# A change to a kernel

A Trainium2 kernel in raw Bass. Each change is traced through the code before it is run; then its result is given, and at the end why.

## The inputs

From the reference program:

~~~python
kernel_name = 'mk_hybrid_d1_jaxref_r8_f02bd1'
~~~

The reference program's inputs, by name, type and shape:

~~~text
L0_attn_a_x: float32 [16, 256, 128]
L0_attn_a_fwd_in_proj_w: float32 [512, 128]
L0_attn_a_fwd_conv_w: float32 [256, 4]
L0_attn_a_fwd_conv_b: float32 [256]
L0_attn_a_fwd_x_proj_w: float32 [40, 256]
L0_attn_a_fwd_dt_proj_w: float32 [256, 8]
L0_attn_a_fwd_dt_proj_b: float32 [256]
L0_attn_a_fwd_A_log: float32 [256, 16]
L0_attn_a_fwd_D: float32 [256]
L0_attn_a_fwd_out_proj_w: float32 [128, 256]
L0_attn_a_bwd_in_proj_w: float32 [512, 128]
L0_attn_a_bwd_conv_w: float32 [256, 4]
L0_attn_a_bwd_conv_b: float32 [256]
L0_attn_a_bwd_x_proj_w: float32 [40, 256]
L0_attn_a_bwd_dt_proj_w: float32 [256, 8]
L0_attn_a_bwd_dt_proj_b: float32 [256]
L0_attn_a_bwd_A_log: float32 [256, 16]
L0_attn_a_bwd_D: float32 [256]
L0_attn_a_bwd_out_proj_w: float32 [128, 256]
L0_attn_a_ln_gamma: float32 [128]
L0_attn_a_ln_beta: float32 [128]
L0_attn_b_ln1_g: float32 [128]
L0_attn_b_ln1_b: float32 [128]
L0_attn_b_ln2_g: float32 [128]
L0_attn_b_ln2_b: float32 [128]
L0_attn_b_att_time_mix: float32 [1, 1, 128]
L0_attn_b_att_combined_mix: float32 [1, 1, 128]
L0_attn_b_time_decay: float32 [128]
L0_attn_b_time_first: float32 [128]
L0_attn_b_Wk: float32 [128, 128]
L0_attn_b_Wv: float32 [128, 128]
L0_attn_b_Wr: float32 [128, 128]
L0_attn_b_Wo: float32 [128, 128]
L0_attn_b_ffn_time_mix: float32 [1, 1, 128]
L0_attn_b_ffn_combined_mix: float32 [1, 1, 128]
L0_attn_b_Fk: float32 [512, 128]
L0_attn_b_Fv: float32 [128, 512]
L0_attn_b_Fr: float32 [128, 128]
L0_ffn_gate_weight: float32 [8, 128]
L0_ffn_ln_gamma: float32 [128]
L0_ffn_ln_beta: float32 [128]
L0_ffn_wi: float32 [8, 128, 512]
L0_ffn_wo: float32 [8, 512, 128]
L0_ffn_conf_w1: float32 [64, 128]
L0_ffn_conf_b1: float32 [64]
L0_ffn_conf_w2: float32 [1, 64]
L0_ffn_conf_b2: float32 [1]
L0_ffn_comp_w: float32 [1, 128]
L0_ffn_comp_b: float32 [1]
~~~

## The kernel

This version passes the check below. Parts that the changes do not touch are left out, as marked.

~~~python
from contextlib import ExitStack
import concourse.bass as bass
from concourse import mybir
F32 = mybir.dt.float32
BF16 = mybir.dt.bfloat16
I32 = mybir.dt.int32
ALU = mybir.AluOpType
ACT = mybir.ActivationFunctionType
AX = mybir.AxisListType
P = 128
BATCH, T, D = 16, 256, 128
NTOK = BATCH * T
TILES = NTOK // P
GROUPS = 8
TG = TILES // GROUPS
QUARTERS = 4
TQ = TILES // QUARTERS
# ... lines 18 to 23 left out
CHUNKS = BATCH // CB
# ... lines 25 to 43 left out
EXPERTS, CAP, FF = 8, 256, 512
# ... lines 45 to 50 stand in the diff
        "D_f0", "D_f1", "D_b0", "D_b1", "ffn_g", "ffn_b", "ln1_g", "ln1_b", "ln2_g", "ln2_b",
        "att_tm", "att_cm", "ffn_tm", "ffn_cm", "decay", "first", "lo_mask", "hi_mask"]
# ... lines 53 to 60 stand in the diff
        sems = {}
        def sem(name):
            if name not in sems:
                sems[name] = ctx.enter_context(nc.semaphore(name))
# ... lines 65 to 71 stand in the diff
        wo = sb("wo", [P, EXPERTS, FT, D])
        w_misc = sb("w_misc", [P, 5120])
# ... lines 74 to 93 stand in the diff
        outproj = w_misc[:, 3488:4000].rearrange("p (r h n) -> p r h n", r=2, h=HALVES)
# ... lines 95 to 98 left out
        spare = [v[:].rearrange("p a b -> p (a b)") if len(v.shape) == 3 else v[:].rearrange("p a b c -> p (a b c)")
# ... lines 100 to 110 left out
        X = [PS[:, 0:2, :], PS[:, 2:4, :]]
        CB1 = PS[:, 4, :]
        G = PS[:, 5, :]
        Y = PS[:, 6:8, :]
        yo = tokn
        def flat(ap):
# ... lines 117 to 132 stand in the diff
        rS = work[:, 3 * NTOK:4 * NTOK]
        wsq = w_misc[:, 0:640].rearrange("p (w n) -> p w n", w=5)
# ... lines 135 to 166 stand in the diff
                                     scale=col("ffn_g"), bias=col("ffn_b")).then_inc(sem(f"e{f}_dT"), 1)
            for e in range(EXPERTS):
# ... lines 169 to 172 left out
                nc.scalar.activation(hT[:, e % 2].rearrange("p i c -> p (i c)"), flat(PS[:, b:b + 2, :]),
# ... lines 174 to 220 stand in the diff
                    pe.wait_ge(sem(f"e{f}_gelu"), e - 1)
                for i in range(FT):
                    last = mm(PS[:, 4 + 2 * (e % 2) + i // 2, CAP * (i % 2):CAP * (i % 2) + CAP],
                              wi[:, e, P * i:P * i + P], dispT[:, CAP * e:CAP * e + CAP], start=True, stop=True)
                last.then_inc(sem(f"e{f}_h"), 1)
# ... lines 226 to 231 stand in the diff
                dve.wait_ge(sem(f"{name}_xm0"), g + 1)
                link(nc.vector.scalar_tensor_tensor(out=xg, in0=xT[:, 2 * g:2 * g + 2, PAD - 1:PAD - 1 + T],
                                                    scalar=prev_w, in1=xg, op0=ALU.mult, op1=ALU.add))
                nc.vector.scalar_tensor_tensor(out=xg, in0=xT[:, 2 * g:2 * g + 2, PAD + 1:PAD + 1 + T],
# ... lines 236 to 320 stand in the diff
                if g % 2 == 0:
                    pe.wait_ge(sem(ready), g // 2 + 1)
                if g >= 2:
                    pe.wait_ge(sem(f"{name}_out"), g - 1)
# ... lines 325 to 327 left out
        def act_turn(act, name, scale, bias):
            for g in range(GROUPS):
                act.wait_ge(sem(f"{name}_in"), g + 1)
                nc.scalar.activation(xT[:, 2 * g:2 * g + 2, PAD:PAD + T],
                                     PS[:, g % 2, :].rearrange("p (b t) -> p b t", b=2), ACT.Identity,
                                     scale=scale, bias=bias).then_inc(sem(f"{name}_out"), 1)
# ... lines 334 to 384 left out
                pe.wait_ge(sem("m_gfree"), number)
# ... lines 386 to 430 left out
        def act_bank(act, u, task):
# ... lines 432 to 442 left out
                    act.wait_ge(sem("m_gfree"), task_number(u, ("back", h, 1)) + 1)
                nc.scalar.activation(sz[:, v % 2, task[1], b], G, ACT.Copy).then_inc(sem("m_gfree"), 1)
            elif kind == "conv":
                nc.scalar.activation(xc[:, v % 2, task[1], b], G, ACT.Identity,
                                     bias=col(f"conv_b_{d}{task[1]}")).then_inc(sem("m_gfree"), 1)
# ... lines 448 to 450 left out
                nc.scalar.activation(raw[:, b], G[0:BC + RANK], ACT.Copy).then_inc(sem("m_gfree"), 1)
            elif kind == "dt":
                h = task[1]
                bias = col(f"dt_b_{d}{h}")
                if v >= 1 and q == 0:
                    act.wait_ge(sem("m_ysum"), STEPS * (v - 1) + STATE * h + 1)
                nc.scalar.activation(aux[h][:, b], G, ACT.Abs, bias=bias)
# ... lines 458 to 465 stand in the diff
            nc.scalar.activation(t2, t2, ACT.Silu).then_inc(sem(done), 1)
# ... lines 467 to 485 left out
            act.wait_ge(sem("m_gfree"), task_number(v - 1 + h, ("dt", h, 1)) + 1)
# ... lines 487 to 490 left out
        def dve_bank(dve, u, task):
            number = task_number(u, task)
            kind, q = task[0], task[-1]
            if kind == "back":
# ... lines 495 to 498 left out
                nc.vector.tensor_tensor(yg[:, h, block512(q)], G, sz[:, w % 2, h, block512(q)], ALU.mult).then_inc(
                    sem("m_gfree"), 1)
# ... lines 501 to 508 stand in the diff
            pool.wait_ge(sem("m_dt"), 2 * v + h + 1)
            if v >= 2:
                pool.wait_ge(sem("m_g"), task_number(v - 1, ("back", h, 1)) + 1)
            nc.gpsimd.tensor_tensor(du[:, v % 2, h], dt[:, v % 2, h], xc[:, v % 2, h], ALU.mult).then_inc(
# ... lines 513 to 515 left out
                dve.wait_ge(sem("m_gfree"), task_number(v - 1, ("xp", 1)) + 1)
# ... lines 517 to 529 left out
        def _(sp):
# ... lines 531 to 533 left out
            for dst, src in (
# ... lines 535 to 537 left out
                (xproj[:, 0], xproj_in[:, 0]), (xproj[:, 1], xproj_in[:, 1]),
# ... lines 539 to 547 stand in the diff
                sp.dma_start(x[:, TQ * q:TQ * q + TQ, :], x_dram[q]).then_inc(sem(f"x_back{q}"), 16)
            sp.wait_ge(sem("m_ysum"), STEPS * UNITS)
            for q in (2, 3):
                sp.dma_start(x[:, TQ * q:TQ * q + TQ, :], x_dram[q]).then_inc(sem(f"x_back{q}"), 16)
            sp.dma_start(wi[:], wi_in).then_inc(sem("wi_in"), 16)
# ... lines 553 to 558 left out
            for q in range(QUARTERS):
                sp.wait_ge(sem("e1_x"), q + 1)
                sp.dma_start(out_dram[q], x[:, TQ * q:TQ * q + TQ, :]).then_inc(sem("stored"), 16)
# ... lines 562 to 577 stand in the diff
                    s = STEPS * u + k
# ... lines 579 to 588 left out
                    if k in (8, 16) and u == UNITS - 1:
# ... lines 590 to 610 stand in the diff
                        pool.wait_ge(sem("b_sig"), 1)
# ... lines 612 to 625 stand in the diff
            flat_a = acols[:].rearrange("p r h n -> p (r h n)")
            nc.scalar.activation(flat_a, flat_a, ACT.Exp).then_inc(sem("a_exp"), 1)
# ... lines 628 to 673 left out
# ... lines 674 to 683 stand in the diff
            nc.scalar.activation(small[:, 3:4], small[:, 2:3], ACT.Exp, scale=-1.0)
            nc.scalar.activation(small[:, 4:5], col("first"), ACT.Exp).then_inc(sem("b_ed"), 1)
            for g in range(GROUPS):
                act.wait_ge(sem("t3_out"), g + 1)
                nc.scalar.activation(xm[:, 512 * g:512 * g + 512].rearrange("p (b t) -> p b t", b=2),
                                     xT[:, 2 * g:2 * g + 2, PAD:PAD + T], ACT.Copy,
                                     scale=col("att_tm")).then_inc(sem("b_xm0"), 1)
            for g in range(GROUPS):
# ... lines 692 to 695 left out
                nc.scalar.activation(kS[:, sl], kS[:, sl], ACT.Exp).then_inc(sem("b_exp"), 1)
            act.wait_ge(sem("b_rcopy"), GROUPS)
            nc.scalar.activation(rS, rS, ACT.Sigmoid).then_inc(sem("b_sig"), 1)
            for g in range(GROUPS):
# ... lines 700 to 706 stand in the diff
                nc.scalar.activation(xm[:, 512 * g:512 * g + 512].rearrange("p (b t) -> p b t", b=2),
                                     xT[:, 2 * g:2 * g + 2, PAD:PAD + T], ACT.Copy,
                                     scale=col("ffn_tm")).then_inc(sem("c_xm0"), 1)
# ... lines 710 to 722 left out
        def _(pe):
# ... lines 724 to 765 left out
            for g in range(GROUPS):
                pe.wait_ge(sem("b_sy"), g + 1)
                if g >= 2:
                    pe.wait_ge(sem("b_x2"), g - 1)
                for i in range(TG):
                    t0 = PAD + P * (i % 2)
                    dst = PS[:, g % 2, D * i:D * i + D]
                    mm(dst, xT[:, 2 * g + i // 2, t0:t0 + P], ident[:], start=True, stop=False)
                    last = mm(dst, kvS[:, 512 * g + P * i:512 * g + P * i + P], wsq[:, 3, :], start=False, stop=True)
                last.then_inc(sem("b_att"), 1)
            pe_turn(pe, "t4", tokn, "n4_out")
            for g in range(GROUPS):
                pe.wait_ge(sem("c_xm"), g + 1)
                if g == 0:
                    pe.wait_ge(sem("t4_out"), GROUPS)
                    pe.wait_ge(sem("b_rcopy"), GROUPS)
# ... lines 782 to 804 left out
        def _(dve):
            chain = [0]
            def link(ins):
# ... lines 808 to 820 stand in the diff
                last = nc.vector.tensor_tensor(convw[:, rev], convw[:, rev], w1, ALU.mult)
            last.then_inc(sem("m_weights"), 1)
            dve.wait_ge(sem("n0_out"), QUARTERS)
# ... lines 824 to 831 left out
            for u in range(UNITS):
# ... lines 833 to 839 left out
                for k in range(STEPS):
# ... lines 841 to 856 left out
                    nc.vector.tensor_tensor_scan(hs[:, s % 3, way], dA[s % 3][:, way], xk[:, way], 0.0,
                                                 ALU.mult, ALU.add).then_inc(sem("m_scan"), 1)
# ... lines 859 to 883 stand in the diff
                link(nc.vector.scalar_tensor_tensor(out=mix[:, 2 * i:2 * i + 1], in0=col(cm), scalar=col("lo_mask"),
# ... lines 885 to 890 left out
            for g in range(GROUPS):
                sl = slice(512 * g, 512 * g + 512)
                dve.wait_ge(sem("b_k"), g + 1)
                nc.vector.tensor_scalar(kS[:, sl], PS[:, g % 2, :], CLAMP, None, ALU.min).then_inc(sem("b_min"), 1)
                dve.wait_ge(sem("b_exp"), g + 1)
                dve.wait_ge(sem("b_v"), g + 1)
                nc.vector.tensor_tensor(kvS[:, sl], PS[:, 2 + g % 2, :], kS[:, sl], ALU.mult).then_inc(
# ... lines 898 to 904 stand in the diff
                nc.vector.tensor_tensor_scan(a3[:, sl], ed, kvS[:, sl], 0.0, ALU.mult, ALU.add)
# ... lines 906 to 915 left out
            for g in range(GROUPS):
# ... lines 917 to 924 stand in the diff
                nc.vector.tensor_tensor(k2[:, g % 2, 2:4], k2[:, g % 2, 2:4], k2[:, g % 2, 2:4],
                                        ALU.mult).then_inc(sem("b_sqv"), 1)
                dve.wait_ge(sem("b_gate"), g + 1)
                xg = x[:, TG * g:TG * g + TG, :].rearrange("p t d -> p (t d)")
                link(nc.vector.tensor_tensor(sg[:, g % 2, :], sg[:, g % 2, :], PS[:, 4, :], ALU.mult))
# ... lines 930 to 936 stand in the diff
# ... lines 937 to 955 left out
# ... lines 956 to 962 stand in the diff
# ... lines 963 to 969 left out
        "outproj_in": np.stack([w[A + d + "out_proj_w"].T.reshape(HALVES, P, D).transpose(1, 0, 2) for d in dirs],
                               axis=1),
# ... lines 972 to 989 left out
~~~

## The check

Each version is built for the chip and then run in the instruction-level simulator with its race detector on. The run must end, and the outputs must be finite and agree with the reference within bounds. A version can fail by a data race, a semaphore race, a deadlock, NaN or inf, wrong values, a read of memory that it has not written, or a refusal by the build. The simulator fills memory that was never written with NaN and refuses most reads of bytes that still belong to an earlier tile.

## Change 1, to the kernel above

~~~diff
--- before.py
+++ after.py
@@ -45,6 +45,8 @@
 FT = FF // P
 SLOTS = EXPERTS * CAP
 STILES = SLOTS // P
+SE = CAP // P
+ROW = D + 2
 CLAMP = 60.0
 EPS = 1e-5
 COLS = ["conv_b_f0", "conv_b_f1", "conv_b_b0", "conv_b_b1", "dt_b_f0", "dt_b_f1", "dt_b_b0", "dt_b_b1",
@@ -53,8 +55,8 @@
 COL = {n: i for i, n in enumerate(COLS)}
 def layer(nc, x_in, cols_in, alog_in, rows_in, conv_in, inproj_in, xproj_in, dtproj_in, outproj_in, wsq_in,
           fk_in, fv_in, gate_in, wi_in, wo_in, ident_in, sel_in, tri_in, route_in, out):
-    dispatched = nc.dram_tensor("dispatched", (SLOTS + NTOK, D), F32, kind="Internal").ap()
-    expert_rows = nc.dram_tensor("expert_rows", (SLOTS, D), F32, kind="Internal").ap()
+    dispatched = [nc.dram_tensor(f"dispatched{f}", (SLOTS + NTOK, ROW), F32, kind="Internal").ap() for f in range(2)]
+    combined = [nc.dram_tensor(f"combined{f}", (SLOTS + NTOK, D), F32, kind="Internal").ap() for f in range(2)]
     with ExitStack() as ctx:
         def sb(name, shape, dt=F32):
             return ctx.enter_context(nc.sbuf_tensor(name, shape, dt))
@@ -65,7 +67,8 @@
             return sems[name]
         x = sb("x", [P, TILES, D])
         r = sb("r", [P, TILES, D])
-        tokn = sb("tokn", [P, TILES, D])
+        rows_out = sb("rows_out", [P, TILES, ROW])
+        tokn = rows_out[:, :, 0:D]
         xT = sb("xT", [P, BATCH, TP])
         work = sb("work", [P, 4 * NTOK])
         wi = sb("wi", [P, EXPERTS, FF])
@@ -74,20 +77,23 @@
         sel = sb("sel", [96, 2 * STATE, P], BF16)
         ident = sb("ident", [P, P])
         tri = sb("tri", [P, 2, P], BF16)
-        route = sb("route", [P, EXPERTS + 1 + TILES])
+        route = sb("route", [P, EXPERTS + 2 * TILES + STILES])
         cols = sb("cols", [P, len(COLS)])
         rows = sb("rows", [P, 2, D])
         acols = sb("acols", [P, 2, HALVES, STATE])
         gateT = sb("gateT", [P, EXPERTS])
-        small = sb("small", [P, 16])
+        small = sb("small", [P, 9])
         stats = sb("stats", [P, TILES, 6])
         mv = sb("mv", [P, TILES, 2])
-        sd = sb("sd", [P, TILES])
-        rstd = sb("rstd", [P, TILES])
+        var = sb("var", [P, 2, TILES])
+        rstd = sb("rstd", [P, 2, TILES])
+        shift = sb("shift", [P, 2, TILES])
+        minus_half = sb("minus_half", [P, 2, TQ])
         PS = ctx.enter_context(nc.psum_tensor("PS", [P, 8, 512], F32))
-        ecol, negone = small[:, 0:1], small[:, 1:2]
         def col(name):
             return cols[:, COL[name]:COL[name] + 1]
+        def tiles_of(q):
+            return slice(TQ * q, TQ * q + TQ)
         inproj = w_misc[:, 0:1024].rearrange("p (r n) -> p r n", r=2)
         convw = w_misc[:, 1024:3072].rearrange("p (r k n) -> p r k n", r=2, k=TAPS)
         xproj = w_misc[:, 3072:3488].rearrange("p (r h n) -> p r h n", r=2, h=HALVES)
@@ -117,16 +123,15 @@
             return ap.rearrange("p a n -> p (a n)")
         eo = work[:, 0:2048].rearrange("p (s d) -> p s d", s=STILES)
         dispT = work[:, 2048:4096]
-        rowsin = work[:, 4096:6144].rearrange("p (s d) -> p s d", s=STILES)
-        hT = work[:, 6144:8192].rearrange("p (b i c) -> p b i c", b=2, i=FT)
-        tokT = work[:, 8192:9216].rearrange("p (b t) -> p b t", b=2)
-        rt = [work[:, 9216 + 256 * i:9472 + 256 * i].rearrange("p (t e) -> p t e", e=EXPERTS) for i in range(8)]
-        rs = [work[:, 11264 + 32 * i:11296 + 32 * i] for i in range(12)]
+        hT = work[:, 4096:6144].rearrange("p (b i c) -> p b i c", b=2, i=FT)
+        tokT = work[:, 6144:7168].rearrange("p (b t) -> p b t", b=2)
+        slot_rows = work[:, 7168:7168 + STILES * ROW].rearrange("p (s d) -> p s d", s=STILES)
+        rt = [work[:, 9728 + 64 * i:9792 + 64 * i].rearrange("p (t e) -> p t e", e=EXPERTS) for i in range(8)]
+        rs = [work[:, 11264 + 8 * i:11272 + 8 * i] for i in range(12)]
+        got = r
         onehot = sb("onehot", [P, TILES, EXPERTS], BF16)
         put_at = sb("put_at", [P, TILES], I32)
-        get_at = sb("get_at", [P, TILES], I32)
-        weight = sb("weight", [P, TILES])
-        ones = sb("ones", [P, TILES])
+        back_at = sb("back_at", [P, STILES], I32)
         xm = work[:, 0:NTOK]
         kS = work[:, NTOK:2 * NTOK]
         kvS = work[:, 2 * NTOK:3 * NTOK]
@@ -135,32 +140,47 @@
         fk = w_misc[:, 640:1152]
         fv = w_misc[:, 1152:1664].rearrange("p (i n) -> p i n", i=FT)
         edT = w_misc[:, 1664:1664 + CT].rearrange("p (b t) -> p b t", b=CB)
-        a_s, b_s = r, tokn
         k2 = work[:, NTOK:2 * NTOK].rearrange("p (b i t) -> p b i t", b=2, i=FT)
         sg = work[:, 2 * NTOK:2 * NTOK + 1024].rearrange("p (b t) -> p b t", b=2)
         x_dram = x_in.rearrange("(q t p) d -> q p t d", q=QUARTERS, p=P)
         out_dram = out.rearrange("b t d -> (b t) d").rearrange("(q t p) d -> q p t d", q=QUARTERS, p=P)
         SETUP = 15
         block = ctx.enter_context(nc.Block())
+        def logit_bank(q):
+            return PS[:, 2 + q % 2, 0:TQ * EXPERTS].rearrange("p (t e) -> p t e", e=EXPERTS)
+        def count_bank(q):
+            return PS[:, 4 + q % 2, 0:TQ * EXPERTS].rearrange("p (t e) -> p t e", e=EXPERTS)
         def sp_experts(sp, f):
             sp.wait_ge(sem(f"e{f}_put"), 16 * TILES)
-            sp.dma_start(rowsin, dispatched[0:SLOTS, :].rearrange("(s p) d -> p s d", p=P)).then_inc(
-                sem(f"e{f}_rows"), 16)
-            for e in range(EXPERTS):
-                sp.wait_ge(sem(f"e{f}_eo"), e + 1)
-                sp.dma_start(expert_rows[CAP * e:CAP * e + CAP, :].rearrange("(s p) d -> p s d", p=P),
-                             eo[:, 2 * e:2 * e + 2, :]).then_inc(sem(f"e{f}_stored"), 16)
+            for g in range(4):
+                n = EXPERTS // 4
+                src = dispatched[f][CAP * n * g:CAP * n * (g + 1), :].rearrange("(e p i) d -> p e i d", e=n, i=SE)
+                sp.dma_start(slot_rows[:, SE * n * g:SE * n * (g + 1), :].rearrange("p (e i) d -> p e i d", e=n),
+                             src).then_inc(sem(f"e{f}_rows{g}"), 16)
+            sp.wait_ge(sem(f"e{f}_back"), 16 * STILES)
+            src = combined[f][SLOTS:SLOTS + NTOK, :].rearrange("(t p) d -> p t d", p=P)
+            for q in range(QUARTERS):
+                sp.dma_start(got[:, tiles_of(q), :], src[:, tiles_of(q), :]).then_inc(sem(f"e{f}_got{q}"), 16)
         def act_experts(act, f):
-            act_norm(act, f"e{f}a")
-            act_norm(act, f"e{f}b")
-            for g in range(GROUPS):
-                act.wait_ge(sem(f"e{f}_turned"), g + 1)
-                if g >= 2:
-                    act.wait_ge(sem(f"e{f}_logit"), g - 1)
-                nc.scalar.activation(tokT[:, g % 2, :], PS[:, g % 2, :], ACT.Identity, scale=col("ffn_g"),
-                                     bias=col("ffn_b")).then_inc(sem(f"e{f}_tokT"), 1)
-            act.wait_ge(sem(f"e{f}_sub"), 1)
-            nc.scalar.activation(rt[1], rt[0], ACT.Exp).then_inc(sem(f"e{f}_prob"), 1)
+            for i in range(QUARTERS + 2):
+                if f == 0 and i < QUARTERS:
+                    act.wait_ge(sem("n1_shift"), i + 1)
+                    for j in range(TQ * i, TQ * i + TQ):
+                        last = nc.scalar.activation(yo[:, j, :], yo[:, j, :], ACT.Identity,
+                                                    scale=rstd[:, 0, j:j + 1], bias=shift[:, 0, j:j + 1])
+                    last.then_inc(sem("n1_unit"), 1)
+                if 0 <= i - 1 < QUARTERS:
+                    for g in (2 * i - 2, 2 * i - 1):
+                        act.wait_ge(sem(f"e{f}_turned"), g + 1)
+                        if g >= 2:
+                            act.wait_ge(sem(f"e{f}_logit"), g - 1)
+                        nc.scalar.activation(tokT[:, g % 2, :], PS[:, g % 2, :], ACT.Identity, scale=col("ffn_g"),
+                                             bias=col("ffn_b")).then_inc(sem(f"e{f}_tokT"), 1)
+                if 0 <= i - 2:
+                    act.wait_ge(sem(f"e{f}_sub"), i - 1)
+                    if i >= 4:
+                        act.wait_ge(sem(f"e{f}_den"), i - 3)
+                    nc.scalar.activation(rt[2 + i % 2], rt[i % 2], ACT.Exp).then_inc(sem(f"e{f}_prob"), 1)
             for g in range(STILES // TG):
                 act.wait_ge(sem(f"e{f}_din"), g + 1)
                 nc.scalar.activation(dispT[:, 512 * g:512 * g + 512], PS[:, g % 2, :], ACT.Identity,
@@ -174,47 +194,58 @@
                                      ACT.Gelu).then_inc(sem(f"e{f}_gelu"), 1)
         def pe_experts(pe, f):
             mm = nc.tensor.matmul
-            L = PS[:, 2, 0:TILES * EXPERTS].rearrange("p (t e) -> p t e", e=EXPERTS)
-            def logits(g):
-                pe.wait_ge(sem(f"e{f}_tokT"), g + 1)
-                for i in range(TG):
-                    last = mm(L[:, TG * g + i, :], tokT[:, g % 2, P * i:P * i + P], gateT[:], start=True, stop=True)
-                last.then_inc(sem(f"e{f}_logit"), 1)
-            for g in range(GROUPS):
-                if g % 2 == 0:
-                    pe.wait_ge(sem(f"e{f}b_out"), g // 2 + 1)
-                if g >= 2:
-                    pe.wait_ge(sem(f"e{f}_tokT"), g - 1)
-                for i in range(TG):
-                    last = nc.tensor.transpose(PS[:, g % 2, D * i:D * i + D], tokn[:, TG * g + i, :], ident[:])
-                last.then_inc(sem(f"e{f}_turned"), 1)
-                if g >= 1:
-                    logits(g - 1)
-            logits(GROUPS - 1)
-            pe.wait_ge(sem(f"e{f}_onehot"), 1)
-            oh = onehot[:].rearrange("p t e -> p (t e)")
-            mm(PS[:, 3, 0:256], tri[:, 0, :], oh, start=True, stop=True)
-            mm(PS[:, 3, 256:512], tri[:, 1, :], oh, start=True, stop=True).then_inc(sem(f"e{f}_counts"), 1)
-            pe.wait_ge(sem(f"e{f}_rows"), 16)
+            def counts(q):
+                pe.wait_ge(sem(f"e{f}_onehot"), q + 1)
+                if q >= 2:
+                    pe.wait_ge(sem(f"e{f}_index"), q - 1)
+                earlier = count_bank(q)
+                mm(earlier, tri[:, 0, :], onehot[:, tiles_of(q), :], start=True, stop=False)
+                for j in range(TQ * q + TQ - 1):
+                    to = slice(max(j + 1, TQ * q), TQ * q + TQ)
+                    last = mm(earlier[:, to.start - TQ * q:, :], tri[:, 1, :],
+                              onehot[:, j:j + 1, :].broadcast_to([P, to.stop - to.start, EXPERTS]), start=False,
+                              stop=(j == TQ * q + TQ - 2))
+                last.then_inc(sem(f"e{f}_counts"), 1)
+            for q in range(QUARTERS + 1):
+                if q < QUARTERS:
+                    pe.wait_ge(sem(f"e{f}_out"), q + 1)
+                    for g in (2 * q, 2 * q + 1):
+                        if g >= 2:
+                            pe.wait_ge(sem(f"e{f}_tokT"), g - 1)
+                        for i in range(TG):
+                            last = nc.tensor.transpose(PS[:, g % 2, D * i:D * i + D], tokn[:, TG * g + i, :],
+                                                       ident[:])
+                        last.then_inc(sem(f"e{f}_turned"), 1)
+                    if q >= 2:
+                        pe.wait_ge(sem(f"e{f}_sub"), q - 1)
+                    for g in (2 * q, 2 * q + 1):
+                        pe.wait_ge(sem(f"e{f}_tokT"), g + 1)
+                        for i in range(TG):
+                            last = mm(logit_bank(q)[:, TG * (g % 2) + i, :], tokT[:, g % 2, P * i:P * i + P], gateT[:], start=True,
+                                      stop=True)
+                        last.then_inc(sem(f"e{f}_logit"), 1)
+                if q >= 1:
+                    counts(q - 1)
             for g in range(STILES // TG):
+                pe.wait_ge(sem(f"e{f}_rows{g}"), 16)
                 if g >= 2:
                     pe.wait_ge(sem(f"e{f}_dT"), g - 1)
                 for i in range(TG):
-                    last = nc.tensor.transpose(PS[:, g % 2, D * i:D * i + D], rowsin[:, TG * g + i, :], ident[:])
+                    last = nc.tensor.transpose(PS[:, g % 2, D * i:D * i + D], slot_rows[:, TG * g + i, 0:D], ident[:])
                 last.then_inc(sem(f"e{f}_din"), 1)
             def second(e):
                 pe.wait_ge(sem(f"e{f}_gelu"), e + 1)
                 if e == 0:
                     pe.wait_ge(sem("wo_in"), 16)
-                    pe.wait_ge(sem(f"e{f}_index"), 1)
                 if e >= 2:
                     pe.wait_ge(sem(f"e{f}_eo"), e - 1)
-                for s in range(2):
+                for s in range(SE):
                     for i in range(FT):
                         last = mm(PS[:, 2 + e % 2, D * s:D * s + D], hT[:, e % 2, i, P * s:P * s + P],
                                   wo[:, e, i, :], start=(i == 0), stop=(i == FT - 1))
                 last.then_inc(sem(f"e{f}_o"), 1)
             pe.wait_ge(sem("wi_in"), 16)
+            pe.wait_ge(sem(f"e{f}_index"), QUARTERS)
             for e in range(EXPERTS):
                 pe.wait_ge(sem(f"e{f}_dT"), e // 2 + 1)
                 if e >= 2:
@@ -226,6 +257,27 @@
                 if e >= 1:
                     second(e - 1)
             second(EXPERTS - 1)
+        def pool_experts(pool, f):
+            for i in range(QUARTERS + 3):
+                if f == 0 and i < QUARTERS:
+                    pool.wait_ge(sem("n1_unit"), i + 1)
+                    nc.gpsimd.tensor_tensor(yo[:, tiles_of(i), :], yo[:, tiles_of(i), :],
+                                            rows[:, 0:1, :].broadcast_to([P, TQ, D]), ALU.mult).then_inc(
+                        sem("n1_gamma"), 1)
+                if i < QUARTERS:
+                    pool_rstd(pool, f"e{f}", i, slice(0, 2))
+                if 0 <= i - 3:
+                    pool.wait_ge(sem(f"e{f}_index"), i - 2)
+                    for j in range(TQ * (i - 3), TQ * (i - 2)):
+                        nc.gpsimd.indirect_dma_start(
+                            out=dispatched[f], out_offset=bass.IndirectOffsetOnAxis(ap=put_at[:, j:j + 1], axis=0),
+                            in_=rows_out[:, j, :], in_offset=None).then_inc(sem(f"e{f}_put"), 16)
+            for e in range(EXPERTS):
+                pool.wait_ge(sem(f"e{f}_eo"), e + 1)
+                for s in range(SE * e, SE * e + SE):
+                    nc.gpsimd.indirect_dma_start(
+                        out=combined[f], out_offset=bass.IndirectOffsetOnAxis(ap=back_at[:, s:s + 1], axis=0),
+                        in_=eo[:, s, :], in_offset=None).then_inc(sem(f"e{f}_back"), 16)
         def dve_mix(dve, link, name, prev_w, next_w):
             for g in range(GROUPS):
                 xg = xm[:, 512 * g:512 * g + 512].rearrange("p (b t) -> p b t", b=2)
@@ -236,85 +288,107 @@
                                                scalar=next_w, in1=xg, op0=ALU.mult, op1=ALU.add).then_inc(
                     sem(f"{name}_xm"), 1)
         def dve_experts(dve, link, f):
-            dve_norm_stats(dve, link, f"e{f}a", x)
-            dve_norm_apply(dve, link, f"e{f}a", x, r)
-            dve_norm_stats(dve, link, f"e{f}b", r)
-            dve_norm_apply(dve, link, f"e{f}b", r, tokn)
-            L = PS[:, 2, 0:256].rearrange("p (t e) -> p t e", e=EXPERTS)
-            pre = PS[:, 3, 0:256].rearrange("p (t e) -> p t e", e=EXPERTS)
-            tot = PS[:, 3, 256:512].rearrange("p (t e) -> p t e", e=EXPERTS)
-            mx, mx2, rank, keep, slot, den = rs[0:6]
-            own = route[:, EXPERTS + 1:EXPERTS + 1 + TILES]
+            mx, rank, keep, t1, t2, t3, t4, t5 = rs[2:10]
+            token = route[:, EXPERTS:EXPERTS + TILES]
+            own = route[:, EXPERTS + TILES:EXPERTS + 2 * TILES]
+            pri = route[:, 0:EXPERTS].rearrange("p (t e) -> p t e", t=1).broadcast_to([P, TQ, EXPERTS])
             def per_expert(v):
-                return v.rearrange("p (t e) -> p t e", e=1).broadcast_to([P, TILES, EXPERTS])
-            dve.wait_ge(sem(f"e{f}_logit"), GROUPS)
-            link(nc.vector.tensor_reduce(mx, L, AX.X, ALU.max))
-            nc.vector.tensor_tensor(rt[0], L, per_expert(mx), ALU.subtract).then_inc(sem(f"e{f}_sub"), 1)
-            dve.wait_ge(sem(f"e{f}_sub"), 1)
-            pri = route[:, 0:EXPERTS].rearrange("p (t e) -> p t e", t=1).broadcast_to([P, TILES, EXPERTS])
-            link(nc.vector.scalar_tensor_tensor(out=rt[2], in0=rt[0], scalar=0.0, in1=pri, op0=ALU.is_ge,
-                                                op1=ALU.mult))
-            link(nc.vector.tensor_reduce(mx2, rt[2], AX.X, ALU.max))
-            nc.vector.tensor_tensor(onehot[:], rt[2], per_expert(mx2), ALU.is_equal).then_inc(sem(f"e{f}_onehot"), 1)
-            dve.wait_ge(sem(f"e{f}_onehot"), 1)
-            dve.wait_ge(sem(f"e{f}_prob"), 1)
-            link(nc.vector.tensor_reduce(den, rt[1], AX.X, ALU.add))
-            nc.vector.reciprocal(weight[:], den)
-            dve.wait_ge(sem("ones"), 1)
-            dve.wait_ge(sem(f"e{f}_counts"), 1)
-            nc.vector.memset(rt[4][:, 0:1, :], 0.0)
-            link(nc.vector.tensor_copy(rt[3], tot))
-            for e in range(EXPERTS):
-                last = nc.vector.tensor_tensor_scan(rt[4][:, 1:TILES, e], ones[:, 1:TILES], rt[3][:, 0:TILES - 1, e],
-                                                    0.0, ALU.mult, ALU.add)
+                return v.rearrange("p (t e) -> p t e", e=1).broadcast_to([P, TQ, EXPERTS])
+            def choose(q):
+                qs = tiles_of(q)
+                sub, first = rt[q % 2], rs[q % 2]
+                dve.wait_ge(sem(f"e{f}_logit"), 2 * q + 2)
+                link(nc.vector.tensor_reduce(mx, logit_bank(q), AX.X, ALU.max))
+                if q >= 2:
+                    dve.wait_ge(sem(f"e{f}_prob"), q - 1)
+                nc.vector.tensor_tensor(sub, logit_bank(q), per_expert(mx), ALU.subtract).then_inc(sem(f"e{f}_sub"), 1)
+                dve.wait_ge(sem(f"e{f}_sub"), q + 1)
+                link(nc.vector.scalar_tensor_tensor(out=rt[4], in0=sub, scalar=0.0, in1=pri, op0=ALU.is_ge,
+                                                    op1=ALU.mult))
+                link(nc.vector.tensor_reduce(first, rt[4], AX.X, ALU.max))
+                nc.vector.tensor_tensor(onehot[:, qs, :], rt[4], per_expert(first), ALU.is_equal).then_inc(
+                    sem(f"e{f}_onehot"), 1)
+            def place(q):
+                qs = tiles_of(q)
+                first = rs[q % 2]
+                dve.wait_ge(sem(f"e{f}_onehot"), q + 1)
+                dve.wait_ge(sem(f"e{f}_counts"), q + 1)
+                link(nc.vector.tensor_tensor(rt[5], count_bank(q), onehot[:, qs, :], ALU.mult))
+                link(nc.vector.tensor_reduce(rank, rt[5], AX.X, ALU.add))
+                nc.vector.tensor_scalar(keep, rank, float(CAP), None, ALU.is_lt)
+                link(nc.vector.scalar_tensor_tensor(out=t1, in0=first, scalar=-float(CAP), in1=rank, op0=ALU.mult,
+                                                    op1=ALU.add))
+                link(nc.vector.tensor_tensor(t2, t1, token[:, qs], ALU.subtract))
+                link(nc.vector.tensor_tensor(t3, t2, keep, ALU.mult))
+                link(nc.vector.tensor_tensor(t4, t3, own[:, qs], ALU.add))
+                nc.vector.tensor_copy(put_at[:, qs], t4)
+                dve.wait_ge(sem(f"e{f}_prob"), q + 1)
+                nc.vector.tensor_reduce(t5, rt[2 + q % 2], AX.X, ALU.add).then_inc(sem(f"e{f}_den"), 1)
+                dve.wait_ge(sem(f"e{f}_den"), q + 1)
+                link(nc.vector.reciprocal(mx, t5))
+                nc.vector.tensor_tensor(rows_out[:, qs, D + 1], mx, keep, ALU.mult).then_inc(sem(f"e{f}_index"), 1)
+                dve.wait_ge(sem(f"e{f}_index"), q + 1)
+            for i in range(QUARTERS + 3):
+                if i < QUARTERS:
+                    if f == 0:
+                        dve.wait_ge(sem("n1_gamma"), i + 1)
+                        dve.wait_ge(sem("x_beta"), QUARTERS)
+                        link(nc.vector.tensor_tensor(x[:, tiles_of(i), :], x[:, tiles_of(i), :],
+                                                     yo[:, tiles_of(i), :], ALU.add))
+                    dve_stats(dve, link, f"e{f}", x, i)
+                if 0 <= i - 1 < QUARTERS:
+                    dve_apply(dve, f"e{f}", x, tokn, i - 1, 1)
+                if 0 <= i - 2 < QUARTERS:
+                    choose(i - 2)
+                if 0 <= i - 3:
+                    place(i - 3)
+            link(nc.vector.tensor_scalar(shift[:, 1, :], rstd[:, 0, :], 1.0, None, ALU.add))
+            link(nc.vector.tensor_tensor(shift[:, 0, :], mv[:, :, 0], rstd[:, 0, :], ALU.mult))
+            for j in range(TILES):
+                last = nc.vector.tensor_scalar(x[:, j, :], x[:, j, :], shift[:, 1, j:j + 1], shift[:, 0, j:j + 1],
+                                               ALU.mult, ALU.subtract)
             link(last)
-            link(nc.vector.tensor_tensor(rt[5], rt[4], pre, ALU.add))
-            link(nc.vector.tensor_tensor(rt[6], rt[5], onehot[:], ALU.mult))
-            link(nc.vector.tensor_reduce(rank, rt[6], AX.X, ALU.add))
-            link(nc.vector.tensor_scalar(keep, rank, float(CAP), None, ALU.is_lt))
-            nc.vector.tensor_tensor(weight[:], weight[:], keep, ALU.mult)
-            nc.vector.tensor_scalar(slot, mx2, -float(CAP), float(SLOTS), ALU.mult, ALU.add)
-            link(nc.vector.tensor_tensor(rs[6], rank, keep, ALU.mult))
-            link(nc.vector.tensor_tensor(slot, slot, rs[6], ALU.add))
-            nc.vector.tensor_copy(get_at[:], slot)
-            link(nc.vector.tensor_tensor(rs[7], slot, own, ALU.subtract))
-            link(nc.vector.tensor_tensor(rs[8], rs[7], keep, ALU.mult))
-            link(nc.vector.tensor_tensor(rs[9], rs[8], own, ALU.add))
-            nc.vector.tensor_copy(put_at[:], rs[9]).then_inc(sem(f"e{f}_index"), 1)
+            for g in range(4):
+                dve.wait_ge(sem(f"e{f}_rows{g}"), 16)
+            link(nc.vector.tensor_copy(back_at[:], slot_rows[:, :, D]))
             for e in range(EXPERTS):
                 dve.wait_ge(sem(f"e{f}_o"), e + 1)
-                nc.vector.tensor_copy(eo[:, 2 * e:2 * e + 2, :].rearrange("p s d -> p (s d)"),
-                                      PS[:, 2 + e % 2, 0:2 * D]).then_inc(sem(f"e{f}_eo"), 1)
-            link(nc.vector.tensor_tensor(x[:], x[:], r[:], ALU.add))
-            for q in range(QUARTERS):
-                dve.wait_ge(sem(f"e{f}_got{q}"), 16 * TQ)
-                for j in range(TQ * q, TQ * q + TQ):
-                    last = nc.vector.scalar_tensor_tensor(out=x[:, j, :], in0=tokn[:, j, :], scalar=weight[:, j:j + 1],
-                                                          in1=x[:, j, :], op0=ALU.mult, op1=ALU.add)
-                last.then_inc(sem(f"e{f}_x"), 1)
-        def dve_norm_stats(dve, link, name, src, ready=None):
-            for q in range(QUARTERS):
-                if ready:
-                    dve.wait_ge(sem(ready[0]), ready[1](q))
-                for j in range(TQ * q, TQ * q + TQ):
-                    last = nc.vector.bn_stats(stats[:, j, :], src[:, j, :])
-                link(last)
-                for j in range(TQ * q, TQ * q + TQ):
-                    last = nc.vector.bn_aggr(mv[:, j, :], stats[:, j, :])
-                last.then_inc(sem(f"{name}_var"), 1)
-        def act_norm(act, name):
-            for q in range(QUARTERS):
-                act.wait_ge(sem(f"{name}_var"), q + 1)
-                nc.scalar.activation(sd[:, TQ * q:TQ * q + TQ], mv[:, TQ * q:TQ * q + TQ, 1], ACT.Sqrt,
-                                     bias=ecol).then_inc(sem(f"{name}_sd"), 1)
-        def dve_norm_apply(dve, link, name, src, dst):
-            for q in range(QUARTERS):
-                dve.wait_ge(sem(f"{name}_sd"), q + 1)
-                link(nc.vector.reciprocal(rstd[:, TQ * q:TQ * q + TQ], sd[:, TQ * q:TQ * q + TQ]))
-                for j in range(TQ * q, TQ * q + TQ):
-                    last = nc.vector.tensor_scalar(dst[:, j, :], src[:, j, :], mv[:, j, 0:1], rstd[:, j:j + 1],
-                                                   ALU.subtract, ALU.mult)
-                last.then_inc(sem(f"{name}_out"), 1)
+                for i in range(SE):
+                    last = nc.vector.tensor_scalar(eo[:, SE * e + i, :], PS[:, 2 + e % 2, D * i:D * i + D],
+                                                   slot_rows[:, SE * e + i, D + 1:D + 2], None, ALU.mult)
+                last.then_inc(sem(f"e{f}_eo"), 1)
+        def dve_combine(dve, f, q):
+            dve.wait_ge(sem(f"e{f}_got{q}"), 16)
+            nc.vector.tensor_tensor(x[:, tiles_of(q), :], x[:, tiles_of(q), :], got[:, tiles_of(q), :],
+                                    ALU.add).then_inc(sem(f"e{f}_x"), 1)
+        def dve_stats(dve, link, name, src, q):
+            for j in range(TQ * q, TQ * q + TQ):
+                last = nc.vector.bn_stats(stats[:, j, :], src[:, j, :])
+            link(last)
+            for j in range(TQ * q, TQ * q + TQ):
+                last = nc.vector.bn_aggr(mv[:, j, :], stats[:, j, :])
+            link(last)
+            nc.vector.tensor_scalar(var[:, 0, tiles_of(q)], mv[:, tiles_of(q), 1], EPS, None, ALU.add)
+            nc.vector.tensor_scalar(var[:, 1, tiles_of(q)], mv[:, tiles_of(q), 1], 1.0 + EPS, EPS * EPS, ALU.mult,
+                                    ALU.add).then_inc(sem(f"{name}_var"), 1)
+        def pool_rstd(pool, name, q, which):
+            pool.wait_ge(sem(f"{name}_var"), q + 1)
+            nc.gpsimd.tensor_tensor(rstd[:, which, tiles_of(q)], var[:, which, tiles_of(q)], minus_half[:, which],
+                                    ALU.pow).then_inc(sem(f"{name}_rstd"), 1)
+        def dve_apply(dve, name, src, dst, q, which):
+            dve.wait_ge(sem(f"{name}_rstd"), q + 1)
+            for j in range(TQ * q, TQ * q + TQ):
+                last = nc.vector.tensor_scalar(dst[:, j, :], src[:, j, :], mv[:, j, 0:1],
+                                               rstd[:, which, j:j + 1], ALU.subtract, ALU.mult)
+            last.then_inc(sem(f"{name}_out"), 1)
+        def dve_norm(dve, link, name, src, dst, which, before=None):
+            for i in range(QUARTERS + 1):
+                if i < QUARTERS:
+                    if before:
+                        before(i)
+                    dve_stats(dve, link, name, src, i)
+                if i >= 1:
+                    dve_apply(dve, name, src, dst, i - 1, which)
             dve.wait_ge(sem(f"{name}_out"), QUARTERS)
         def pe_turn(pe, name, src, ready):
             for g in range(GROUPS):
@@ -458,8 +532,10 @@
                 nc.scalar.activation(dt[:, v % 2, h, b], G, ACT.Relu, bias=bias).then_inc(sem("m_gfree"), 1)
             else:
                 c = u - 1
-                nc.scalar.activation(yo[:, TQ * c + 4 * q:TQ * c + 4 * q + 4, :].rearrange("p t d -> p (t d)"), G,
-                                     ACT.Copy).then_inc(sem("m_gfree"), 1)
+                if u == 1 and q == 0:
+                    act.wait_ge(sem("slots_empty"), 16 * 6)
+                nc.scalar.activation(yo[:, TQ * c + 4 * q:TQ * c + 4 * q + 4, :],
+                                     G.rearrange("p (t d) -> p t d", d=D), ACT.Copy).then_inc(sem("m_gfree"), 1)
         def act_silu(act, v, t, done):
             act.wait_ge(sem("m_gfree"), task_number(v - 1, ("z", 1, 1)) + 1)
             t2 = t[:, v % 2].rearrange("p h t -> p (h t)")
@@ -501,8 +577,9 @@
             elif kind == "out" and u > CHUNKS:
                 c = u - 1 - CHUNKS
                 dve.wait_ge(sem("m_g"), number + 1)
-                yc = yo[:, TQ * c + 4 * q:TQ * c + 4 * q + 4, :].rearrange("p t d -> p (t d)")
-                nc.vector.tensor_tensor(yc, yc, G, ALU.add).then_inc(sem("m_gfree"), 1)
+                yc = yo[:, TQ * c + 4 * q:TQ * c + 4 * q + 4, :]
+                nc.vector.tensor_tensor(yc, yc, G.rearrange("p (t d) -> p t d", d=D), ALU.add).then_inc(
+                    sem("m_gfree"), 1)
         def pool_softplus(pool, v, h):
             pool.wait_ge(sem("m_sp"), 2 * v + h + 1)
             nc.gpsimd.tensor_tensor(dt[:, v % 2, h], dt[:, v % 2, h], aux[h], ALU.add).then_inc(sem("m_dt"), 1)
@@ -539,9 +616,14 @@
                 (outproj[:, 0], outproj_in[:, 0]), (outproj[:, 1], outproj_in[:, 1]), (dtproj, dtproj_in),
             ):
                 sp.dma_start(dst, src).then_inc(s, 16)
-            sp.wait_ge(sem("r_zero"), 1)
-            sp.dma_start(dispatched[0:SLOTS, :].rearrange("(s p) d -> p s d", p=P), r[:, 0:STILES, :]).then_inc(
-                sem("slots_zeroed"), 16)
+            sp.wait_ge(sem("slots_made"), 1)
+            for f in range(2):
+                sp.dma_start(dispatched[f][0:SLOTS, :].rearrange("(e p i) d -> p e i d", e=EXPERTS, i=SE),
+                             rows_out[:, 0:STILES, :].rearrange("p (e i) d -> p e i d", e=EXPERTS)).then_inc(
+                    sem("slots_empty"), 16)
+                for i in range(2):
+                    sp.dma_start(combined[f][SLOTS * (i + 1):SLOTS * (i + 2), :].rearrange("(s p) d -> p s d", p=P),
+                                 rows_out[:, 0:STILES, 0:D]).then_inc(sem("slots_empty"), 16)
             sp.wait_ge(sem("m_split"), UNITS)
             sp.wait_ge(sem("m_gfree"), task_number(UNITS - 1, ("dt", 1, 1)) + 1)
             for q in range(2):
@@ -562,16 +644,22 @@
             sp.wait_ge(sem("stored"), 16 * QUARTERS)
         @block.gpsimd
         def _(pool):
-            nc.gpsimd.memset(r[:, 0:STILES, :], 0.0).then_inc(sem("r_zero"), 1)
+            nc.gpsimd.memset(minus_half[:], -0.5).then_inc(sem("minus_half"), 1)
+            pool.wait_ge(sem("minus_half"), 1)
             nc.gpsimd.memset(xT[:, :, 0:PAD], 0.0)
             nc.gpsimd.memset(xT[:, :, PAD + T:TP], 0.0).then_inc(sem("pads_zero"), 1)
-            nc.gpsimd.memset(ones[:], 1.0).then_inc(sem("ones"), 1)
+            nc.gpsimd.memset(rows_out[:, 0:STILES, :], 0.0).then_inc(sem("rows_zero"), 1)
+            for q in range(QUARTERS):
+                pool_rstd(pool, "n0", q, 0)
             def add_beta(q):
                 pool.wait_ge(sem(f"x_back{q}"), 16)
                 xq = x[:, TQ * q:TQ * q + TQ, :]
                 nc.gpsimd.tensor_tensor(xq, xq, rows[:, 1:2, :].broadcast_to([P, TQ, D]), ALU.add).then_inc(
                     sem("x_beta"), 1)
             pool.wait_ge(sem("setup_in"), 16 * SETUP)
+            pool.wait_ge(sem("rows_zero"), 1)
+            nc.gpsimd.tensor_copy(rows_out[:, 0:STILES, D], route[:, EXPERTS + 2 * TILES:]).then_inc(
+                sem("slots_made"), 1)
             pool_softplus(pool, 0, 0)
             for u in range(UNITS):
                 for k in range(STEPS):
@@ -590,21 +678,17 @@
                         add_beta((k - 8) // 8)
             for q in (2, 3):
                 add_beta(q)
+            pool.wait_ge(sem("slots_empty"), 16 * 6)
+            nc.gpsimd.tensor_copy(rows_out[:, :, D], route[:, EXPERTS + TILES:EXPERTS + 2 * TILES]).then_inc(
+                sem("own_rows"), 1)
+            pool.wait_ge(sem("own_rows"), 1)
+            for q in range(QUARTERS):
+                pool_rstd(pool, "n1", q, 0)
             for f in range(2):
+                pool_experts(pool, f)
                 if f == 0:
-                    pool.wait_ge(sem("slots_zeroed"), 16)
-                pool.wait_ge(sem(f"e{f}_index"), 1)
-                for j in range(TILES):
-                    nc.gpsimd.indirect_dma_start(
-                        out=dispatched, out_offset=bass.IndirectOffsetOnAxis(ap=put_at[:, j:j + 1], axis=0),
-                        in_=tokn[:, j, :], in_offset=None).then_inc(sem(f"e{f}_put"), 16)
-                pool.wait_ge(sem(f"e{f}_stored"), 16 * EXPERTS)
-                pool.wait_ge(sem(f"e{f}_put"), 16 * TILES)
-                for j in range(TILES):
-                    nc.gpsimd.indirect_dma_start(
-                        out=tokn[:, j, :], out_offset=None, in_=expert_rows,
-                        in_offset=bass.IndirectOffsetOnAxis(ap=get_at[:, j:j + 1], axis=0)).then_inc(
-                        sem(f"e{f}_got{j // TQ}"), 16)
+                    for q in range(QUARTERS):
+                        pool_rstd(pool, "n3", q, 1)
                 if f == 0:
                     for g in range(GROUPS):
                         pool.wait_ge(sem("b_y"), g + 1)
@@ -612,14 +696,14 @@
                         sl = slice(512 * g, 512 * g + 512)
                         nc.gpsimd.tensor_tensor(kvS[:, sl], kvS[:, sl], rS[:, sl], ALU.mult).then_inc(
                             sem("b_sy"), 1)
+                    for q in range(QUARTERS):
+                        pool_rstd(pool, "n4", q, 0)
                     for g in range(GROUPS):
                         pool.wait_ge(sem("b_relu"), 2 * g + 2)
                         nc.gpsimd.tensor_tensor(k2[:, g % 2, 0:2], k2[:, g % 2, 0:2], k2[:, g % 2, 0:2],
                                                 ALU.mult).then_inc(sem("b_sqp"), 1)
         @block.scalar
         def _(act):
-            act.wait_ge(sem("eps"), 1)
-            act_norm(act, "n0")
             act.wait_ge(sem("setup_in"), 16 * SETUP)
             act.wait_ge(sem("pads_zero"), 1)
             act_turn(act, "t0", 1.0, 0.0)
@@ -674,10 +758,7 @@
             act_leave(act, UNITS - 1, 1)
             for task, _ in bank_tasks(UNITS):
                 act_bank(act, UNITS, task)
-            act_norm(act, "n1")
             act_experts(act, 0)
-            act_norm(act, "n2")
-            act_norm(act, "n3")
             act_turn(act, "t3", col("ln1_g"), col("ln1_b"))
             nc.scalar.activation(small[:, 2:3], col("decay"), ACT.Exp).then_inc(sem("b_ed"), 1)
             act.wait_ge(sem("b_ed"), 1)
@@ -700,7 +781,6 @@
                 act.wait_ge(sem("b_att"), g + 1)
                 nc.scalar.activation(r[:, TG * g:TG * g + TG, :].rearrange("p t d -> p (t d)"), PS[:, g % 2, :],
                                      ACT.Copy).then_inc(sem("b_x2"), 1)
-            act_norm(act, "n4")
             act_turn(act, "t4", col("ln2_g"), col("ln2_b"))
             for g in range(GROUPS):
                 act.wait_ge(sem("t4_out"), g + 1)
@@ -808,13 +888,8 @@
                 chain[0] += 1
                 ins.then_inc(sem("dve_chain"), 1)
                 dve.wait_ge(sem("dve_chain"), chain[0])
-            nc.vector.memset(ecol, EPS).then_inc(sem("eps"), 1)
             dA4 = [v.rearrange("p (b t) -> p b t", b=CB) for v in dA]
-            for q in range(QUARTERS):
-                dve.wait_ge(sem(f"x_in{q}"), 16)
-            dve.wait_ge(sem("slots_zeroed"), 16)
-            dve_norm_stats(dve, link, "n0", x)
-            dve_norm_apply(dve, link, "n0", x, r)
+            dve_norm(dve, link, "n0", x, r, 0, before=lambda q: dve.wait_ge(sem(f"x_in{q}"), 16))
             dve.wait_ge(sem("setup_in"), 16 * SETUP)
             for rev in range(2):
                 w1 = inproj[:, rev, 0:INNER].rearrange("p (k n) -> p k n", k=1).broadcast_to([P, TAPS, INNER])
@@ -859,25 +934,19 @@
             for task, _ in bank_tasks(UNITS):
                 dve_bank(dve, UNITS, task)
             dve.wait_ge(sem("m_gfree"), bank_count(UNITS + 1))
-            dve.wait_ge(sem("x_beta"), QUARTERS)
-            dve_norm_stats(dve, link, "n1", yo)
-            for q in range(QUARTERS):
-                dve.wait_ge(sem("n1_sd"), q + 1)
-                tiles = range(TQ * q, TQ * q + TQ)
-                nc.vector.reciprocal(rstd[:, TQ * q:TQ * q + TQ], sd[:, TQ * q:TQ * q + TQ])
-                for j in tiles:
-                    last = nc.vector.scalar_tensor_tensor(out=yo[:, j, :], in0=yo[:, j, :], scalar=mv[:, j, 0:1],
-                                                          in1=rows[:, 0, :], op0=ALU.subtract, op1=ALU.mult)
-                link(last)
-                for j in tiles:
-                    last = nc.vector.scalar_tensor_tensor(out=x[:, j, :], in0=yo[:, j, :], scalar=rstd[:, j:j + 1],
-                                                          in1=x[:, j, :], op0=ALU.mult, op1=ALU.add)
-            link(last)
+            for i in range(QUARTERS + 1):
+                if i < QUARTERS:
+                    dve_stats(dve, link, "n1", yo, i)
+                if i >= 1:
+                    dve.wait_ge(sem("n1_rstd"), i)
+                    nc.vector.scalar_tensor_tensor(out=shift[:, 0, tiles_of(i - 1)], in0=mv[:, tiles_of(i - 1), 0],
+                                                   scalar=-1.0, in1=rstd[:, 0, tiles_of(i - 1)], op0=ALU.mult,
+                                                   op1=ALU.mult).then_inc(sem("n1_shift"), 1)
             dve_experts(dve, link, 0)
-            dve_norm_stats(dve, link, "n2", x, ready=("e0_x", lambda q: q + 1))
-            dve_norm_apply(dve, link, "n2", x, r)
-            dve_norm_stats(dve, link, "n3", r)
-            dve_norm_apply(dve, link, "n3", r, tokn)
+            def combine(q):
+                dve_combine(dve, 0, q)
+                dve.wait_ge(sem("e0_x"), q + 1)
+            dve_norm(dve, link, "n3", x, tokn, 1, before=combine)
             mix = small[:, 5:9]
             for i, (tm, cm) in enumerate((("att_tm", "att_cm"), ("ffn_tm", "ffn_cm"))):
                 link(nc.vector.tensor_scalar(mix[:, 2 * i:2 * i + 1], col(tm), -1.0, 1.0, ALU.mult, ALU.add))
@@ -898,7 +967,8 @@
                     sem("b_kv"), 1)
             dve.wait_ge(sem("b_kv"), GROUPS)
             dve.wait_ge(sem("t3_in"), GROUPS)
-            a3, b3 = (v[:].rearrange("p t d -> p (t d)") for v in (a_s, b_s))
+            a3 = r[:].rearrange("p t d -> p (t d)")
+            b3 = rows_out[:].rearrange("p t d -> p (t d)")[:, 0:NTOK]
             ed = edT.rearrange("p b t -> p (b t)")
             for m in range(CHUNKS):
                 sl = slice(CT * m, CT * m + CT)
@@ -917,8 +987,7 @@
                 sl = slice(512 * g, 512 * g + 512)
                 link(nc.vector.reciprocal(kS[:, sl], kS[:, sl]))
                 nc.vector.tensor_tensor(kvS[:, sl], kvS[:, sl], kS[:, sl], ALU.mult).then_inc(sem("b_y"), 1)
-            dve_norm_stats(dve, link, "n4", r, ready=("b_x2", lambda q: 2 * q + 2))
-            dve_norm_apply(dve, link, "n4", r, tokn)
+            dve_norm(dve, link, "n4", r, tokn, 0, before=lambda q: dve.wait_ge(sem("b_x2"), 2 * q + 2))
             dve_mix(dve, link, "c", mix[:, 2:3], mix[:, 3:4])
             for g in range(GROUPS):
                 dve.wait_ge(sem("b_relu"), 2 * g + 2)
@@ -930,7 +999,10 @@
                 link(nc.vector.tensor_tensor(xg, xg, sg[:, g % 2, :], ALU.add))
                 nc.vector.tensor_tensor(xg, xg, PS[:, 6, :], ALU.add).then_inc(sem("b_x3"), 1)
             dve.wait_ge(sem("b_x3"), GROUPS)
+            nc.vector.tensor_copy(rows_out[:, :, D], route[:, EXPERTS + TILES:EXPERTS + 2 * TILES])
             dve_experts(dve, link, 1)
+            for q in range(QUARTERS):
+                dve_combine(dve, 1, q)
 def kernel(**inputs):
     import numpy as np
     import ml_dtypes
@@ -956,7 +1028,9 @@
     tri = np.ones((P, 2, P), ml_dtypes.bfloat16)
     tri[:, 0] = np.triu(np.ones((P, P)), 1)
     tok = np.arange(P)[:, None] + P * np.arange(TILES)[None]
-    route = np.concatenate([np.tile(np.arange(EXPERTS, 0, -1), (P, 1)), np.zeros((P, 1)), SLOTS + tok],
+    spare = (CAP * np.arange(EXPERTS)[None, :, None] + SE * np.arange(P)[:, None, None]
+             + np.arange(SE)[None, None]).reshape(P, STILES)
+    route = np.concatenate([np.tile(np.arange(EXPERTS, 0, -1), (P, 1)), tok, SLOTS + tok, spare],
                            axis=1).astype(np.float32)
     arrays = {
         "x_in": w[A + "x"].reshape(NTOK, D),
~~~

### Trace

1. Hunks in order.
- Constants SE=2 and ROW=130. DRAM `dispatched[f]` is [6144,130] and `combined[f]` is [6144,128].
- `tokn` becomes a strided view of `rows_out` [P,32,130].
- `route` is 88 wide, `small` is 9, `rstd` becomes [P,2,TILES], and `var`, `shift`, `minus_half`, `back_at` are new. `ecol`, `sd`, `ones`, `weight` and `get_at` go.
- `work` is carved anew; `got = r`.
- `sp_experts`, `act_experts`, `pe_experts`, `pool_experts` and `dve_experts` are pipelined by quarter. Logits use banks 2,3 and counts banks 4,5.
- The norms use `pool_rstd` (pow), and n2 is fused into n3.
- Mamba writes to `yo` are reshaped, with a wait on `slots_empty`. SP and Pool set up the slots, and n1 is split over DVE, Act and Pool.
- `b3` is a flat view of `rows_out`, column D is rewritten before f=1, and the host builds a new `route`.

2. Space. In words: rows_out +64, route +47, small −7, var/rstd/shift/minus_half against sd/rstd +144, get_at/weight/ones/back_at −80. Growth is 168 words, or 672 bytes per partition. TP and any further `sb` calls are left out, so no total can be formed. Inside `work`, slot_rows ends at 7168+2080=9248, rt spans 9728..10240, and rs spans 11264..11360. eo, dispT, hT and tokT fill 0..7168. Nothing overlaps.

3. Slot setup. Pool zeroes tiles 0..15 of `rows_out`, waits `rows_zero`, copies route[:,72:88] to column D and increments `slots_made`. SP then issues 2·(1+2)=6 DMAs, giving 96, matching `16 * 6`. The `combined` ranges 2048..4096 and 4096..6144 cover every row later read. Could Act overwrite `yo` during these reads? `if u == 1 and q == 0: act.wait_ge(sem("slots_empty"), 16 * 6)` precedes its write at the first chunk. The task order is left out; q=0 first is the natural reading. Pool waits for the same count before its first scatter.

4. Norm arithmetic. For a double norm, the second variance is v/(v+eps). The product of the two factors is 1/sqrt(v+eps(v+eps)) = 1/sqrt(v(1+EPS)+EPS²), whose radicand is exactly `var[:,1]`. The residual x+(x−m)s equals x(1+s)−m·s, matching `shift[:,1]` and `shift[:,0]` under mult, subtract. After n2, `r` is next written by the scan and by `b_x2`, whose residual comes from `xT`; the printed lines need no n2 result.

5. Reuse of var, rstd and shift. e0 stats(0) writes var tiles 0..7. DVE has by then waited `n1_rstd` up to 4, so Pool's reads are over. Pool writes rstd for e0 quarter i after `n1_unit` i+1, so Act's scale reads are over. DVE rewrites shift only after `n1_gamma` 4, which follows `n1_unit` 4. n3, n4 and e1 each start after every earlier rstd has been awaited by `dve_apply`.

6. Pipeline for f=0, looking for a cycle.
- n1_shift 1..4 are all issued before `dve_experts`.
- Trip 0: Act unit 1, Pool gamma 1, DVE stats 0, Pool rstd 0.
- Trip 1: Act unit 2 comes before its tokT work; gamma 2; stats 1; apply 0 gives out 1. PE transposes g=0,1 and Act makes tokT 1,2.
- Trip 2: unit 3, gamma 3, stats 2, apply 1 gives out 2, choose(0) needs logit 2. Act handles g=2,3, then waits sub 1.
- Trip 3: unit 4, stats 3, apply 2, choose(1) on logit 4, place(0) on counts 1 and prob 1. PE runs counts(0) after onehot 1. Pool's index 1 wait follows its rstd(3), needing var 4, which DVE gives before place(0).
- Trip 4: Act waits sub 3 and den 1; choose(2) waits prob 1; PE waits sub 1 for q=2 and sub 2 for q=3.
- End: counts(2) waits index 1, counts(3) waits index 2, place(3) waits prob 4.
Each target is produced earlier in the chain, so no cycle forms.

7. Small buffers. rt[0/1] is rewritten at q≥2 after prob q−1. rt[2/3] is rewritten by Act at i≥4 after den i−3. choose(q) writes rs[q%2] while place(q−1) uses the other parity. rs[2:10] yields eight names for eight targets.

8. Counts. For q=0, the triangular matmul starts all 64 columns of bank 4. j=0 adds to tiles 1..7 and j=6 adds to tile 7. For q=3, j=0..23 go to all eight tiles and j=24..30 to the later ones. Tile t receives every earlier tile once. One start per bank precedes the adds, so the Trainium skill's zero-region rule in PSUM — Partial Sum Buffer is respected. Bank 4 is reused at q=2 after index 1. The matmul with the last `stop` writes only tile 7; by the same page last_mm has no observable effect on hardware.

9. Indices. With first = 8−e, t1 = −256(8−e)+rank. Subtracting tok, masking, then adding 2048+tok gives 256e+rank when kept, else 2048+tok. Column D carries 2048+tok, or the spare row 256e+2p+i for empty slots; all are distinct. The load "(e p i)" puts slot 256e+2p+i at slot_rows[p,2e+i]. Transposes keep column 128i+p of expert e, and output half s returns to partition p. Thus `slot_rows[:, SE*e+i, D+1]` and `back_at` match the row. Dropped tokens read zeros from `combined`.

10. Banks and DMA. PE waits `index` 4 before h writes banks 4..7 and before `second` writes banks 2,3, so DVE's count and logit reads have ended. din transposes in banks 0,1 follow all tokT. SP waits put 512 before loading rows, and back 256 before loading `got`. Both are full counts, and each group or quarter load has its own semaphore. `r` has no live reader at either load in the printed lines.

11. Second pass. b3 spoils columns D and D+1. n4 rewrites 0:D; `tensor_copy(rows_out[:, :, D], ...)` rewrites D before e1_index on the same DVE queue; place writes D+1. Each `combined[f]` and `dispatched[f]` is separate, so f=1 meets fresh slots.

12. Legality. The Pool operands of pow are all SBUF and [P,8] or [P,2,8]; `minus_half` is awaited. The Trainium skill does not say whether Pool accepts pow. DVE instructions take one PSUM tensor input each. Broadcast onehot has step zero on a read only. Removed names `negone` and `ones` do not appear in the printed remainder; the omitted `spare` list is not visible.

13. Weighing. No certain fault was found. Residual risks are pow on Pool, SBUF total and hidden uses. The riskiest new access is the scatter of `rows_out[:, j, :]`, holding bytes from DVE and Pool; `pool.wait_ge(sem(f"e{f}_index"), i - 2)` together with `own_rows` closes it. The forecast is a pass.

Verdict before the run: it passes the check (chance of passing: 77 in 100).

### Result

The version failed with a data race.

~~~text
PsumBankConflict: PSUM bank conflict (core 0): PE WRITE(PS) and the earlier Activation READ(PS) both use PSUM bank 0, partitions 0-31, and nothing orders them: the earlier instruction is Activation instruction #1108 and engine PE is only synchronized with Activation instructions through #1107.
Prior Instruction I-4400 : ACT Activation wait:S[b_att]>=7 out=[dt.float32@r_set+3072:[[4096, 128], [1, 512]]] in=[dt.float32@PS_set:[[4096, 128], [1, 512]], 0, 1, 0] func=ActivationFunctionType.Copy  update:S[b_x2]++1
Current Instruction I-10044 :  PE Matmult wait:S[n4_out]>=1 out=[dt.float32@PS_set:[[4096, 128], [1, 128]]] in=[dt.float32@ident_set:[[128, 128], [1, 128]], dt.float32@rows_out_set:[[4160, 128], [1, 128]]] start_tensor_calc=True stop_tensor_calc=True is_transpose=True tile_size=(128, 128) tile_position=(0, 0) 
~~~

## Trying a fix

The PE write is the first `t4` transpose, which waits `n4_out` 1. The Activation read, #1108, is the `b_att` 7 copy: offset 3072 of `r` is 6·512, so g=6, bank 0. PE's own `b_x2` waits stop at g-1=6 for g=7, hence #1107. The old code ran statistics for all four quarters, up to `b_x2` 8, before any `n4_out`. The new `dve_norm` issues `dve_apply` 0 after statistics 0 and 1, so `n4_out` 1 implies only `b_x2` 4. Bank 1, g=7, is exposed alike. PE must await `b_x2` 8 before `t4`; waiting there keeps the quarter pipeline, whereas delaying `n4_out` would undo it. At `t3`, PE has already awaited all four `e0_dT` copies; e1 starts after `b_x3` 8, so neither needs the wait.

~~~diff
--- before.py
+++ after.py
@@ -854,4 +854,5 @@
                     last = mm(dst, kvS[:, 512 * g + P * i:512 * g + P * i + P], wsq[:, 3, :], start=False, stop=True)
                 last.then_inc(sem("b_att"), 1)
+            pe.wait_ge(sem("b_x2"), GROUPS)
             pe_turn(pe, "t4", tokn, "n4_out")
             for g in range(GROUPS):
~~~

`b_x2` reaches exactly 8 from the eight Act copies, so the wait puts both last bank reads before the transposes. Each copy needs only `b_att`, which PE has already issued, so no cycle forms, and no memory is added. `t4` then follows Act's reads in banks 0 and 1. The remaining risk is a later fault in the c phase or the second expert pass, parts of which are left out; the first pass ran through the same code. Chance of passing: 85 in 100.

The patched version passed the check.

The run confirms that the wait orders the Act copies before `t4`; the patched version was not run on a chip. The patch cures the fault. It orders slightly more than the fault requires: "PE must await `b_x2` 8 before `t4`" is more than g=0 needs, since 7 frees bank 0 and 8 is needed for g=1 in bank 1. The quarter pipeline of `dve_norm` stays, and the printed lines show no further place to mend. That `e1` needs no such wait rests in part on lines of the c phase that are left out; for those the passing run alone speaks.

## Why change 1 failed

The deciding rule is that two engines on one PSUM bank and quadrant must be ordered, whatever bytes they touch. It comes from the Trainium skill's page PSUM — Partial Sum Buffer, which says that such an overlap raises `PSUM_COLLISION` and that colliding reads mostly return wrong data, so a chip is exposed whenever the two meet. Before the change, the wait on `n4_out` gave this order, and the removed `act_norm(act, "n4")`, later in Act's queue than the copies, gave it a second time.

The trace in hindsight. The trace did not visit the t4 turn. Step 5 mentions n4 only for `var`, `rstd` and `shift` ("n3, n4 and e1 each start after every earlier rstd has been awaited"). Step 10 checks banks only inside the expert block, so step 13's "No certain fault was found" rested on an unexamined handoff. The forecast of a pass in step 13 was false, and its list of residual risks, with the scatter as the riskiest new access, named the wrong places.

That forecast held only if `n4_out` still implied what it had implied, which no step tested. The printed lines were enough to refute that: `before=lambda q: dve.wait_ge(sem("b_x2"), 2 * q + 2)`, the loop order in `dve_norm`, and `pe.wait_ge(sem("b_x2"), g - 1)` in the `b_att` loop.

Step 12 left `pow` on Pool open; the patched version passed with it.

To carry over. When a change lets a semaphore rise earlier, as turning a stats-then-apply pass into a per-quarter pipeline does, recompute what each of its counts now implies. Check every instruction that reuses a PSUM bank on such a count against the earlier accesses of other engines to the same bank and quadrant. Where no other wait orders the two, add one.
